# A change to a kernel

A Trainium2 kernel in raw Bass. Each change is traced through the code before it is run; then its result is given, and at the end why.

## The inputs

From the reference program:

~~~python
kernel_name = 'mk_cond_resid_d2_seqx_r4_1578d0'
~~~

The reference program's inputs, by name, type and shape:

~~~text
x: float32 [8, 256, 1024]
condB_coeff: float32 [8]
itok_B_0_23: int32 [8]
mask_Bx4096x4096_ik1: int32 [8, 1024, 1024]
L0_cond_W: float32 [1024, 1024]
L0_cond_b: float32 [1024]
L1_cond_W: float32 [1024, 1024]
L1_cond_b: float32 [1024]
L1_cond_lora_As: float32 [32, 1024, 16]
L1_cond_lora_Bs: float32 [32, 16, 1024]
~~~

## The kernel

This version passes the check below.

~~~python
from contextlib import ExitStack
import concourse.bass as bass
from concourse import mybir
ALU = mybir.AluOpType
ACT = mybir.ActivationFunctionType
F32 = mybir.dt.float32
F32R = mybir.dt.float32r
I32 = mybir.dt.int32
P = 128
BANK = 512
RING = 4
SCALING = 2.0
def cond_residual_two_layers(nc, x, coeff, slot_ids, mask, w0, b0, w1, b1, lora_a, lora_b, out):
    NB, T, D = x.shape
    SLOTS, _, R = lora_a.shape
    KT = D // P
    ST = T // P
    NH = D // BANK
    PAIR = BANK // T
    XG = KT // PAIR
    OG = ST * NH
    WCH = 4
    WG = 2 * KT
    W0C = D // WCH
    LR = 3 * 2 * R
    KS = LR + 2
    assert PAIR == 2 and ST == 2 and NH == 2 and XG == 4 and OG == 4 and LR == 96
    with ExitStack() as ctx:
        def sb(name, shape, dt):
            return ctx.enter_context(nc.sbuf_tensor(name, shape, dt))
        def sem(name):
            return ctx.enter_context(nc.semaphore(name))
        ident = sb("ident", [P, P], F32)
        coeff_all = sb("coeff_all", [P, NB], F32)
        coeff_pairs = sb("coeff_pairs", [P, NB, 2], F32)
        coeff_now = sb("coeff_now", [P, 2], F32)
        ids = sb("ids", [1, NB], I32)
        b0_rows = sb("b0_rows", [KT, P], F32)
        b0_cols = sb("b0_cols", [P, KT], F32)
        w_stage = sb("w_stage", [P, 2, D * W0C // P], F32)
        w0_t = sb("w0_t", [P, KT, D], F32)
        w1_hi = sb("w1_hi", [P, KT, D], F32R)
        w1_lo = sb("w1_lo", [P, KT, D], F32R)
        masks = sb("masks", [P, RING, D], I32)
        sums = masks[:].bitcast(F32)
        wc_hi = sb("wc_hi", [P, RING, D], F32R)
        wc_lo = sb("wc_lo", [P, RING, D], F32R)
        x_rows = sb("x_rows", [P, ST, D], F32)
        x_hi = sb("x_hi", [P, KT, T], F32R)
        x_lo = sb("x_lo", [P, KT, T], F32R)
        y_hi = sb("y_hi", [P, KT, T], F32R)
        y_lo = sb("y_lo", [P, KT, T], F32R)
        a_raw = sb("a_raw", [P, KT, R], F32)
        a_parts = sb("a_parts", [P, KT, 3, 2 * R], F32R)
        b_raw = sb("b_raw", [P, D], F32)
        b_stack = sb("b_stack", [P, D], F32R)
        h_stack = sb("h_stack", [P, T], F32R)
        z_rows = sb("z_rows", [P, OG, BANK], F32)
        y_ps = [ctx.enter_context(nc.psum_tensor(f"y_ps{j}", [P, BANK], F32)) for j in range(XG)]
        z_ps = [ctx.enter_context(nc.psum_tensor(f"z_ps{j}", [P, BANK], F32)) for j in range(2)]
        t_ps = [ctx.enter_context(nc.psum_tensor(f"t_ps{j}", [P, BANK], F32)) for j in range(2)]
        consts_in = sem("consts_in")
        ids_in = sem("ids_in")
        b1_in = sem("b1_in")
        x_half_in = [sem(f"x_half_in{j}") for j in range(2)]
        x_in = sem("x_in")
        w_in = [sem(f"w_in{j}") for j in range(3)]
        mask_in = [sem(f"mask_in{j}") for j in range(RING)]
        lora_in = sem("lora_in")
        z_out = [sem(f"z_out{g}") for g in range(OG)]
        ident_zero = sem("ident_zero")
        ident_done = sem("ident_done")
        pairs_done = sem("pairs_done")
        b1_done = sem("b1_done")
        ones_done = sem("ones_done")
        diag_done = sem("diag_done")
        lora_hi_done = sem("lora_hi_done")
        lora_lo_done = sem("lora_lo_done")
        b0_ps = sem("b0_ps")
        b0_done = sem("b0_done")
        wt_ps = sem("wt_ps")
        w0_left = sem("w0_left")
        w0_right = sem("w0_right")
        w1_hi_done = sem("w1_hi_done")
        w1_lo_done = sem("w1_lo_done")
        xt_ps = sem("xt_ps")
        x_hi_done = sem("x_hi_done")
        x_lo_done = sem("x_lo_done")
        coeff_set = sem("coeff_set")
        signed_done = sem("signed_done")
        sum_done = sem("sum_done")
        wc_hi_done = sem("wc_hi_done")
        wc_lo_done = sem("wc_lo_done")
        block_used = sem("block_used")
        y_full = sem("y_full")
        y_hi_done = sem("y_hi_done")
        y_lo_done = sem("y_lo_done")
        h_full = sem("h_full")
        h_hi_done = sem("h_hi_done")
        h_lo_done = sem("h_lo_done")
        z_full = sem("z_full")
        z_done = sem("z_done")
        x_v = x.rearrange("b (s p) d -> b p s d", p=P)
        mask_v = mask.rearrange("b (k p) o -> b k p o", p=P)
        out_v = out.rearrange("b (s p) (h n) -> b s h p n", p=P, n=BANK)
        w0_v = w0.rearrange("(a p) (q c) -> q p a c", p=P, c=W0C)
        w1_v = w1.rearrange("(h a p) (q c) -> h q p a c", p=P, h=NH, c=BANK)
        la_v = lora_a.rearrange("s (k p) r -> s p k r", p=P)
        stages = [w_stage[:, 0], w_stage[:, 1], z_rows[:].rearrange("p g n -> p (g n)")]
        w_chunks = [stages[j % 3].rearrange("p (a c) -> p a c", c=W0C if j < WCH else BANK) for j in range(2 * WCH)]
        t_bank = (0, 1, 1, 0)
        def need(eng, s, n):
            if not (isinstance(n, int) and n <= 0):
                eng.wait_ge(s, n)
        def weight_bank(j):
            if j < WG:
                return z_ps[j % 2]
            return (z_ps + t_ps)[j % 4] if j < WG + KT else y_ps[j % 4]
        def block_read(eng, b, k):
            if k < 0:
                b, k = b - 1, k + KT
            if isinstance(b, int) and b < 0:
                return
            if k == KT - 1:
                eng.wait_ge(y_full, XG * b + XG)
            else:
                eng.wait_ge(block_used, (KT - 1) * b + k + 1)
        block = ctx.enter_context(nc.Block())
        @block.sync
        def _(sp):
            def load_x(b):
                need(sp, xt_ps, XG * b)
                sp.dma_start(x_rows[:], x_v[bass.ds(b, 1)].rearrange("a p s d -> (a p) s d")).then_inc(x_in, 16)
            def load_mask(b, k):
                need(sp, wc_lo_done, KT * b + k - RING + 1)
                sp.dma_start(masks[:, k % RING, :],
                             mask_v[bass.ds(b, 1), k].rearrange("a p o -> (a p) o")).then_inc(mask_in[k % RING], 16)
            def load_weight(j):
                need(sp, wt_ps, 4 * (j - 2))
                src = w0_v[j] if j < WCH else w1_v[(j - WCH) // 2, (j - WCH) % 2]
                sp.dma_start(w_chunks[j], src).then_inc(w_in[j % 3], 16)
            def load_lora(b):
                slot = sp.value_load(ids[0:1, bass.ds(b, 1)], min_val=0, max_val=SLOTS - 1)
                need(sp, lora_lo_done, 4 * b)
                sp.dma_start(a_raw[:], la_v[bass.ds(slot, 1)].rearrange("a p k r -> (a p) k r")).then_inc(lora_in, 16)
                for j in range(6):
                    sp.dma_start(b_raw[j * R:(j + 1) * R, :],
                                 lora_b[bass.ds(slot, 1)].rearrange("a r o -> (a r) o")).then_inc(lora_in, 16)
            for h in range(2):
                sp.dma_start(x_rows[:, :, h * D // 2:(h + 1) * D // 2],
                             x_v[0][:, :, h * D // 2:(h + 1) * D // 2]).then_inc(x_half_in[h], 16)
            load_weight(0)
            load_mask(0, 0)
            load_weight(1)
            for k in range(1, RING):
                load_mask(0, k)
            load_weight(2)
            load_weight(3)
            load_mask(0, 4)
            load_mask(0, 5)
            load_weight(4)
            load_mask(0, 6)
            load_mask(0, 7)
            load_weight(5)
            load_mask(1, 0)
            sp.wait_ge(ids_in, 16)
            load_lora(0)
            load_x(1)
            load_weight(6)
            load_mask(1, 1)
            load_weight(7)
            for k in range(2, KT):
                load_mask(1, k)
            with sp.Fori(1, NB - 1) as b:
                load_lora(b)
                load_x(b + 1)
                for k in range(KT):
                    load_mask(b + 1, k)
            load_lora(NB - 1)
        @block.gpsimd
        def _(pool):
            pool.memset(ident[:], 0.0).then_inc(ident_zero, 1)
            pool.wait_ge(ident_zero, 1)
            pool.affine_select(out=ident[:], in_=ident[:], compare_op=ALU.not_equal, fill=1.0, base=0,
                               pattern=[[-1, P]], channel_multiplier=1).then_inc(ident_done, 1)
            pool.wait_ge(consts_in, 32)
            pool.tensor_scalar(coeff_pairs[:, :, 0], coeff_all[:], 2.0, None, ALU.mult).then_inc(pairs_done, 1)
            pool.tensor_scalar(coeff_pairs[:, :, 1], coeff_all[:], -1.0, None, ALU.mult).then_inc(pairs_done, 1)
            pool.wait_ge(ident_done, 1)
            def raise_diagonal(j):
                pool.wait_ge(w_in[j % 3], 16 * (j // 3 + 1))
                if j < WCH:
                    per = W0C // P
                    blocks = [w_chunks[j][:, j * per + n, n * P:(n + 1) * P] for n in range(per)]
                else:
                    h, q = divmod(j - WCH, 2)
                    blocks = [w_chunks[j][:, n, n * P:(n + 1) * P] for n in range(BANK // P)] if h == q else []
                for blk in blocks:
                    pool.tensor_tensor(blk, blk, ident[:], ALU.add).then_inc(diag_done, 1)
            for j in range(WCH):
                raise_diagonal(j)
            pool.wait_ge(diag_done, 8)
            pool.wait_ge(b1_in, 32)
            pool.tensor_copy(b_stack[LR:KS, :], b_raw[LR:KS, :]).then_inc(b1_done, 1)
            pool.wait_ge(b1_done, 1)
            pool.tensor_tensor(b_stack[LR:KS, :], b_raw[LR:KS, :], b_stack[LR:KS, :].bitcast(F32),
                               ALU.subtract).then_inc(b1_done, 1)
            pool.wait_ge(b1_done, 2)
            pool.tensor_copy(b_stack[LR:LR + 1, :], b_raw[LR:LR + 1, :]).then_inc(b1_done, 1)
            pool.wait_ge(b1_done, 3)
            for j in range(WCH, 2 * WCH):
                raise_diagonal(j)
            def lora_low(b):
                pool.wait_ge(lora_hi_done, 4 * (b + 1))
                for n in range(3):
                    pool.tensor_tensor(a_parts[:, :, n, R:2 * R], a_raw[:],
                                       a_parts[:, :, n, 0:R].bitcast(F32), ALU.subtract).then_inc(lora_lo_done, 1)
                pool.wait_ge(lora_lo_done, 4 * b + 3)
                pool.tensor_tensor(b_stack[4 * R:LR, :], b_raw[4 * R:LR, :],
                                   b_stack[4 * R:LR, :].bitcast(F32), ALU.subtract).then_inc(lora_lo_done, 1)
            with pool.Fori(0, NB) as b:
                lora_low(b)
        @block.tensor
        def _(pe):
            def weight_group(j):
                c, g = divmod(j, 4)
                if g == 0:
                    pe.wait_ge(w_in[c % 3], 16 * (c // 3 + 1))
                    pe.wait_ge(diag_done, (2, 4, 6, 8, 12, 12, 12, 16)[c])
                bank = weight_bank(j)
                if j < WG + 2:
                    need(pe, (w0_left, w0_right)[j % 2], j // 2)
                elif j < WG + 4:
                    pe.wait_ge(x_lo_done, XG)
                elif WG + KT <= j < WG + KT + 4:
                    pe.wait_ge(y_lo_done, PAIR * (j - WG - KT + 1))
                else:
                    pe.wait_ge(w1_lo_done, j - WG - 3)
                for n in range(4):
                    blk = (w_chunks[c][:, (g % 2) * 4 + n, (g // 2) * P:(g // 2 + 1) * P] if c < WCH
                           else w_chunks[c][:, n, g * P:(g + 1) * P])
                    ins = pe.transpose(bank[:, n * P:(n + 1) * P], blk, ident[:])
                ins.then_inc(wt_ps, 1)
            def x_group(b, g):
                if isinstance(b, int) and b == 0:
                    pe.wait_ge(x_half_in[g // 2], 16)
                elif g == 0:
                    pe.wait_ge(x_in, 16 * b)
                if isinstance(b, int) and b == 1 and g < 2:
                    pe.wait_ge(w1_lo_done, 7 + g)
                if g == 2:
                    pe.wait_ge(x_lo_done, XG * b + 2)
                if g == 3:
                    pe.wait_ge(x_lo_done, XG * b + 1)
                    need(pe, h_lo_done, b)
                bank = t_ps[t_bank[g]]
                for n in range(PAIR):
                    for s in range(ST):
                        ins = pe.transpose(bank[:, n * T + s * P:n * T + (s + 1) * P],
                                           x_rows[:, s, (PAIR * g + n) * P:(PAIR * g + n + 1) * P], ident[:])
                ins.then_inc(xt_ps, 1)
            def layer0_block(b, k):
                if k == 0:
                    pe.wait_ge(x_lo_done, XG * (b + 1))
                    need(pe, y_lo_done, KT * b)
                pe.wait_ge(wc_lo_done, KT * b + k + 1)
                for o in range(KT):
                    acc = y_ps[o // PAIR][:, (o % PAIR) * T:(o % PAIR + 1) * T]
                    for n, (w, xs) in enumerate(((wc_hi, x_hi), (wc_hi, x_lo), (wc_lo, x_hi))):
                        ins = pe.matmul(acc, w[:, k % RING, o * P:(o + 1) * P], xs[:, k, :],
                                        start=(k == 0 and o % PAIR == 0 and n == 0),
                                        stop=(k == KT - 1 and n == 2), skip_group_check=True)
                    if k == KT - 1 and o % PAIR == PAIR - 1:
                        ins.then_inc(y_full, 1)
                if k < KT - 1:
                    ins.then_inc(block_used, 1)
            def layer1_group(b, g, ks=range(KT), first=False):
                s, h = g % ST, g // ST
                if g == 0 and first:
                    pe.wait_ge(w1_lo_done, WG // 2)
                if g == 2 and first:
                    pe.wait_ge(w1_lo_done, WG)
                if ks[0] == 0:
                    need(pe, z_done, OG * b + g - 1)
                for k in ks:
                    if g == 0:
                        pe.wait_ge(y_lo_done, KT * b + k + 1)
                    for n, (ys, w) in enumerate(((y_hi, w1_hi), (y_hi, w1_lo), (y_lo, w1_hi))):
                        pe.matmul(z_ps[g % 2][:], ys[:, k, s * P:(s + 1) * P], w[:, k, h * BANK:(h + 1) * BANK],
                                  start=(k == 0 and n == 0), stop=False)
            def lora_hidden(b, first, last):
                if first:
                    pe.wait_ge(ones_done, 1)
                    pe.wait_ge(b1_done, 3)
                pe.wait_ge(lora_lo_done, 4 * (b + 1))
                if not last:
                    pe.wait_ge(x_lo_done, XG * (b + 1) + 1)
                for k in range(KT):
                    for n, ys in enumerate((y_hi, y_lo)):
                        ins = pe.matmul(t_ps[0][0:LR, 0:T], a_parts[:, k].rearrange("p n r -> p (n r)"), ys[:, k, :],
                                        start=(k == 0 and n == 0), stop=(k == KT - 1 and n == 1))
                ins.then_inc(h_full, 1)
            def close_group(b, g):
                s, h = g % ST, g // ST
                if g == 0:
                    pe.wait_ge(h_lo_done, b + 1)
                    pe.wait_ge(h_hi_done, b + 1)
                pe.matmul(z_ps[g % 2][:], h_stack[0:KS, s * P:(s + 1) * P], b_stack[0:KS, h * BANK:(h + 1) * BANK],
                          start=False, stop=True).then_inc(z_full, 1)
            def batch(b, first=False, last=False):
                for k in range(KT):
                    layer0_block(b, k)
                    if first:
                        for j in (range(2 * k + 6, 2 * k + 8) if k < 5 else range(4 * k - 4, 4 * k) if k < 7 else ()):
                            weight_group(j)
                if not last:
                    x_group(b + 1, 0)
                    x_group(b + 1, 1)
                layer1_group(b, 0, first=first)
                if first:
                    for j in range(24, 28):
                        weight_group(j)
                lora_hidden(b, first, last)
                layer1_group(b, 1, range(KT // 2))
                close_group(b, 0)
                if first:
                    for j in range(28, 32):
                        weight_group(j)
                layer1_group(b, 1, range(KT // 2, KT))
                close_group(b, 1)
                if not last:
                    x_group(b + 1, 2)
                    x_group(b + 1, 3)
                for g in (2, 3):
                    layer1_group(b, g, first=first)
                    close_group(b, g)
            pe.wait_ge(ident_done, 1)
            for g in range(XG):
                x_group(0, g)
            for j in range(4):
                weight_group(j)
            pe.wait_ge(consts_in, 32)
            pe.transpose(y_ps[0][:, 0:KT], b0_rows[:], ident[0:KT, 0:KT]).then_inc(b0_ps, 1)
            weight_group(4)
            weight_group(5)
            pe.wait_ge(b0_done, 1)
            batch(0, first=True)
            with pe.Fori(1, NB - 1) as b:
                batch(b)
            batch(NB - 1, last=True)
        @block.scalar
        def _(act):
            def set_coeff(b):
                need(act, signed_done, KT * b)
                act.activation(coeff_now[:], coeff_pairs[:, bass.ds(b, 1), :].rearrange("p a n -> p (a n)"),
                               ACT.Copy).then_inc(coeff_set, 1)
                act.wait_ge(coeff_set, b + 1)
            def signed_mask(b, k):
                act.wait_ge(mask_in[k % RING], 16 * (2 * b + k // RING + 1))
                act.activation(sums[:, k % RING, :], masks[:, k % RING, :], ACT.Identity,
                               bias=coeff_now[:, 1:2], scale=coeff_now[:, 0:1]).then_inc(signed_done, 1)
            def weights_high(b, k):
                act.wait_ge(sum_done, KT * b + k + 1)
                block_read(act, b, k - RING)
                act.activation(wc_hi[:, k % RING, :], sums[:, k % RING, :], ACT.Copy).then_inc(wc_hi_done, 1)
            def step(b, k, more=True):
                if k < KT - 1:
                    signed_mask(b, k + 1)
                elif more:
                    set_coeff(b + 1)
                    signed_mask(b + 1, 0)
                weights_high(b, k)
            def x_high(b, g):
                act.wait_ge(xt_ps, XG * b + g + 1)
                act.activation(x_hi[:, PAIR * g:PAIR * (g + 1), :], t_ps[t_bank[g]][:].rearrange(
                    "p (n t) -> p n t", n=PAIR), ACT.Copy).then_inc(x_hi_done, 1)
            def w0_left_copy(k):
                act.wait_ge(wt_ps, 2 * k + 1)
                act.activation(w0_t[:, k, 0:BANK], weight_bank(2 * k)[:], ACT.Copy).then_inc(w0_left, 1)
            def w1_high(j):
                act.wait_ge(wt_ps, j + 1)
                h, k = divmod(j - WG, KT)
                act.activation(w1_hi[:, k, h * BANK:(h + 1) * BANK], weight_bank(j)[:],
                               ACT.Copy).then_inc(w1_hi_done, 1)
            def y_high(b, g):
                act.wait_ge(y_full, XG * b + g + 1)
                for o in range(PAIR * g, PAIR * (g + 1)):
                    act.activation(y_hi[:, o, :], y_ps[g][:, (o % PAIR) * T:(o % PAIR + 1) * T], ACT.Identity,
                                   bias=b0_cols[:, o:o + 1]).then_inc(y_hi_done, 1)
            def h_high(b):
                act.wait_ge(h_full, b + 1)
                act.activation(h_stack[0:LR, :], t_ps[0][0:LR, 0:T], ACT.Copy, scale=SCALING).then_inc(h_hi_done, 1)
            def z_copy(b, g):
                act.wait_ge(z_full, OG * b + g + 1)
                need(act, z_out[g], 16 * b)
                act.activation(z_rows[:, g, :], z_ps[g % 2][:], ACT.Copy).then_inc(z_done, 1)
            def store(b, g):
                s, h = g % ST, g // ST
                act.wait_ge(z_done, OG * b + g + 1)
                act.dma_start(out_v[bass.ds(b, 1), s, h].rearrange("a p n -> (a p) n"),
                              z_rows[:, g, :]).then_inc(z_out[g], 16)
            def lora_high(b):
                act.wait_ge(lora_in, 16 * 7 * (b + 1))
                need(act, z_full, OG * b)
                for n in range(3):
                    act.activation(a_parts[:, :, n, 0:R], a_raw[:], ACT.Copy).then_inc(lora_hi_done, 1)
                act.activation(b_stack[0:LR, :], b_raw[0:LR, :], ACT.Copy).then_inc(lora_hi_done, 1)
            def batch(b, first=False, last=False):
                for k in range(0 if first else RING, KT):
                    step(b, k, not last and not first)
                    if first and k < KT - 2:
                        w0_left_copy(k + 2)
                    if first and k >= KT - 2:
                        for j in range(4 * k - 8, 4 * k - 4):
                            w1_high(j)
                    if k == RING + 1 and not first:
                        lora_high(b)
                for g in range(XG):
                    y_high(b, g)
                if not last:
                    x_high(b + 1, 0)
                    x_high(b + 1, 1)
                if first:
                    lora_high(b)
                    set_coeff(b + 1)
                    signed_mask(b + 1, 0)
                if not last:
                    step(b + 1, 0)
                    step(b + 1, 1)
                if first:
                    for j in range(24, 28):
                        w1_high(j)
                h_high(b)
                if first:
                    for j in range(28, 32):
                        w1_high(j)
                if not last:
                    step(b + 1, 2)
                z_copy(b, 0)
                store(b, 0)
                z_copy(b, 1)
                if not last:
                    x_high(b + 1, 2)
                    x_high(b + 1, 3)
                store(b, 1)
                if not last:
                    step(b + 1, 3)
                for g in (2, 3):
                    z_copy(b, g)
                    store(b, g)
            act.dma_start(coeff_all[:], coeff.rearrange("(a n) -> a n", a=1).to_broadcast([P, NB])).then_inc(consts_in, 16)
            act.dma_start(b0_rows[:], b0.rearrange("(k p) -> k p", p=P)).then_inc(consts_in, 16)
            act.dma_start(ids[:], slot_ids.rearrange("(a n) -> a n", a=1)).then_inc(ids_in, 16)
            for j in range(2):
                act.dma_start(b_raw[LR + j:LR + j + 1, :], b1.rearrange("(a n) -> a n", a=1)).then_inc(b1_in, 16)
            x_high(0, 0)
            x_high(0, 1)
            act.wait_ge(pairs_done, 2)
            set_coeff(0)
            x_high(0, 2)
            x_high(0, 3)
            signed_mask(0, 0)
            w0_left_copy(0)
            w0_left_copy(1)
            act.wait_ge(b0_ps, 1)
            act.activation(b0_cols[:], y_ps[0][:, 0:KT], ACT.Copy).then_inc(b0_done, 1)
            act.wait_ge(b0_done, 1)
            batch(0, first=True)
            with act.Fori(1, NB - 1) as b:
                batch(b)
            batch(NB - 1, last=True)
            for g in range(OG):
                act.wait_ge(z_out[g], 16 * NB)
        @block.vector
        def _(dve):
            def weights_sum(b, k):
                dve.wait_ge(signed_done, KT * b + k + 1)
                if isinstance(b, int) and b == 0:
                    dve.wait_ge(w0_left, k + 1)
                    dve.wait_ge(w0_right, k + 1)
                dve.tensor_tensor(sums[:, k % RING, :], sums[:, k % RING, :], w0_t[:, k, :],
                                  ALU.add).then_inc(sum_done, 1)
            def weights_low(b, k):
                dve.wait_ge(wc_hi_done, KT * b + k + 1)
                dve.wait_ge(sum_done, KT * b + k + 1)
                dve.tensor_tensor(wc_lo[:, k % RING, :], sums[:, k % RING, :],
                                  wc_hi[:, k % RING, :].bitcast(F32), ALU.subtract).then_inc(wc_lo_done, 1)
            def step(b, k, more=True):
                if k < KT - 1:
                    weights_sum(b, k + 1)
                elif more:
                    weights_sum(b + 1, 0)
                weights_low(b, k)
            def w0_right_copy(k):
                dve.wait_ge(wt_ps, 2 * k + 2)
                dve.tensor_copy(w0_t[:, k, BANK:D], weight_bank(2 * k + 1)[:]).then_inc(w0_right, 1)
            def x_low(b, g):
                dve.wait_ge(x_hi_done, XG * b + g + 1)
                dve.tensor_tensor(x_lo[:, PAIR * g:PAIR * (g + 1), :],
                                  t_ps[t_bank[g]][:].rearrange("p (n t) -> p n t", n=PAIR),
                                  x_hi[:, PAIR * g:PAIR * (g + 1), :].bitcast(F32),
                                  ALU.subtract).then_inc(x_lo_done, 1)
            def w1_low(j):
                dve.wait_ge(w1_hi_done, j - WG + 1)
                h, k = divmod(j - WG, KT)
                dve.tensor_tensor(w1_lo[:, k, h * BANK:(h + 1) * BANK], weight_bank(j)[:],
                                  w1_hi[:, k, h * BANK:(h + 1) * BANK].bitcast(F32),
                                  ALU.subtract).then_inc(w1_lo_done, 1)
            def y_low(b, g):
                dve.wait_ge(y_hi_done, KT * b + PAIR * (g + 1))
                for o in range(PAIR * g, PAIR * (g + 1)):
                    dve.scalar_tensor_tensor(out=y_lo[:, o, :], in0=y_ps[g][:, (o % PAIR) * T:(o % PAIR + 1) * T],
                                             scalar=b0_cols[:, o:o + 1], in1=y_hi[:, o, :].bitcast(F32),
                                             op0=ALU.add, op1=ALU.subtract).then_inc(y_lo_done, 1)
            def h_low(b):
                dve.wait_ge(h_hi_done, b + 1)
                dve.scalar_tensor_tensor(out=h_stack[2 * R:4 * R, :], in0=t_ps[0][2 * R:4 * R, 0:T], scalar=SCALING,
                                         in1=h_stack[2 * R:4 * R, :].bitcast(F32),
                                         op0=ALU.mult, op1=ALU.subtract).then_inc(h_lo_done, 1)
            def batch(b, first=False, last=False):
                for k in range(0 if first else RING, KT):
                    step(b, k, not last and not first)
                    if first and k < KT - 2:
                        w0_right_copy(k + 2)
                    if first and k >= KT - 2:
                        for j in range(4 * k - 8, 4 * k - 4):
                            w1_low(j)
                for g in range(XG):
                    y_low(b, g)
                if not last:
                    x_low(b + 1, 0)
                    x_low(b + 1, 1)
                    if first:
                        weights_sum(b + 1, 0)
                    step(b + 1, 0)
                    step(b + 1, 1)
                if first:
                    for j in range(24, 28):
                        w1_low(j)
                h_low(b)
                if first:
                    for j in range(28, 32):
                        w1_low(j)
                if not last:
                    step(b + 1, 2)
                    x_low(b + 1, 2)
                    x_low(b + 1, 3)
                    step(b + 1, 3)
            dve.memset(h_stack[LR:P, :].bitcast(F32), 1.0).then_inc(ones_done, 1)
            for g in range(XG):
                x_low(0, g)
            w0_right_copy(0)
            weights_sum(0, 0)
            w0_right_copy(1)
            dve.wait_ge(b0_done, 1)
            batch(0, first=True)
            with dve.Fori(1, NB - 1) as b:
                batch(b)
            batch(NB - 1, last=True)
def kernel(x, condB_coeff, itok_B_0_23, mask_Bx4096x4096_ik1, L0_cond_W, L0_cond_b, L1_cond_W, L1_cond_b,
           L1_cond_lora_As, L1_cond_lora_Bs):
    import numpy as np
    import concourse.bacc as bacc
    from concourse.bass_utils import run_bass_kernel_spmd
    nc = bacc.Bacc("TRN2", target_bir_lowering=False, num_devices=1, dynamic_dma_scratch_size=1024)
    given = {"x": x, "coeff": condB_coeff, "slot_ids": itok_B_0_23, "mask": mask_Bx4096x4096_ik1,
             "w0": L0_cond_W, "b0": L0_cond_b, "w1": L1_cond_W, "b1": L1_cond_b,
             "lora_a": L1_cond_lora_As, "lora_b": L1_cond_lora_Bs}
    arrays, args = {}, []
    for name, a in given.items():
        a = np.ascontiguousarray(a)
        arrays[f"in_{name}"] = a
        args.append(nc.dram_tensor(f"in_{name}", a.shape, mybir.dt.from_np(a.dtype), kind="ExternalInput").ap())
    args.append(nc.dram_tensor("out", arrays["in_x"].shape, F32, kind="ExternalOutput").ap())
    cond_residual_two_layers(nc, *args)
    result = run_bass_kernel_spmd(nc, [arrays], core_ids=[0])
    return result.results[0]["out"]
~~~

## The check

Each version is built for the chip and then run in the instruction-level simulator with its race detector on. The run must end, and the outputs must be finite and agree with the reference within bounds. A version can fail by a data race, a semaphore race, a deadlock, NaN or inf, wrong values, a read of memory that it has not written, or a refusal by the build. The simulator fills memory that was never written with NaN and refuses most reads of bytes that still belong to an earlier tile. The race detector takes semaphore waits and drains, with what follows from them, as order. Queue order serves between TensorE's matmuls and transposes, except in the row-tile case below; on another engine it does not order a compute instruction's write after an earlier compute instruction's read, whatever the distance. It also counts as data races, when nothing orders them, two engines on one PSUM bank and 32-partition quadrant, reads included; two matmuls from different row tiles of one tiling mode into one bank and quadrant; and two Pool instructions in which different Q7 cores both read or both write the same 16 partitions, the cores being counted from each operand's start partition. A wait on an engine's compute instruction covers its earlier compute instructions. Most reads of SBUF or PSUM bytes last written under another tensor's name are refused, padding included.

## Change 1, to the kernel above

~~~diff
--- before.py
+++ after.py
@@ -19,9 +19,8 @@
     PAIR = BANK // T
     XG = KT // PAIR
     OG = ST * NH
-    WCH = 4
     WG = 2 * KT
-    W0C = D // WCH
+    W1C = 2 * NH
     LR = 3 * 2 * R
     KS = LR + 2
     assert PAIR == 2 and ST == 2 and NH == 2 and XG == 4 and OG == 4 and LR == 96
@@ -37,7 +36,7 @@
         ids = sb("ids", [1, NB], I32)
         b0_rows = sb("b0_rows", [KT, P], F32)
         b0_cols = sb("b0_cols", [P, KT], F32)
-        w_stage = sb("w_stage", [P, 2, D * W0C // P], F32)
+        w_stage = sb("w_stage", [P, 2, 2 * D], F32)
         w0_t = sb("w0_t", [P, KT, D], F32)
         w1_hi = sb("w1_hi", [P, KT, D], F32R)
         w1_lo = sb("w1_lo", [P, KT, D], F32R)
@@ -62,9 +61,10 @@
         consts_in = sem("consts_in")
         ids_in = sem("ids_in")
         b1_in = sem("b1_in")
-        x_half_in = [sem(f"x_half_in{j}") for j in range(2)]
+        x_part_in = [sem(f"x_part_in{g}") for g in range(XG)]
         x_in = sem("x_in")
-        w_in = [sem(f"w_in{j}") for j in range(3)]
+        w0_in = [sem(f"w0_in{k}") for k in range(KT)]
+        w1_in = [sem(f"w1_in{c}") for c in range(W1C)]
         mask_in = [sem(f"mask_in{j}") for j in range(RING)]
         lora_in = sem("lora_in")
         z_out = [sem(f"z_out{g}") for g in range(OG)]
@@ -103,11 +103,13 @@
         x_v = x.rearrange("b (s p) d -> b p s d", p=P)
         mask_v = mask.rearrange("b (k p) o -> b k p o", p=P)
         out_v = out.rearrange("b (s p) (h n) -> b s h p n", p=P, n=BANK)
-        w0_v = w0.rearrange("(a p) (q c) -> q p a c", p=P, c=W0C)
+        w0_v = w0.rearrange("(a p) (q c) -> q p a c", p=P, c=P)
         w1_v = w1.rearrange("(h a p) (q c) -> h q p a c", p=P, h=NH, c=BANK)
         la_v = lora_a.rearrange("s (k p) r -> s p k r", p=P)
         stages = [w_stage[:, 0], w_stage[:, 1], z_rows[:].rearrange("p g n -> p (g n)")]
-        w_chunks = [stages[j % 3].rearrange("p (a c) -> p a c", c=W0C if j < WCH else BANK) for j in range(2 * WCH)]
+        w0_blocks = [stages[k // 2 % 3][:, k % 2 * D:(k % 2 + 1) * D].rearrange("p (a c) -> p a c", c=P)
+                     for k in range(KT)]
+        w1_chunks = [stages[(c + 1) % 3].rearrange("p (a c) -> p a c", c=BANK) for c in range(W1C)]
         t_bank = (0, 1, 1, 0)
         def need(eng, s, n):
             if not (isinstance(n, int) and n <= 0):
@@ -135,10 +137,12 @@
                 need(sp, wc_lo_done, KT * b + k - RING + 1)
                 sp.dma_start(masks[:, k % RING, :],
                              mask_v[bass.ds(b, 1), k].rearrange("a p o -> (a p) o")).then_inc(mask_in[k % RING], 16)
-            def load_weight(j):
-                need(sp, wt_ps, 4 * (j - 2))
-                src = w0_v[j] if j < WCH else w1_v[(j - WCH) // 2, (j - WCH) % 2]
-                sp.dma_start(w_chunks[j], src).then_inc(w_in[j % 3], 16)
+            def load_w0(k):
+                need(sp, wt_ps, 2 * (k // 2 * 2 - 4))
+                sp.dma_start(w0_blocks[k], w0_v[k]).then_inc(w0_in[k], 16)
+            def load_w1(c):
+                sp.wait_ge(wt_ps, 4 * (c + 2))
+                sp.dma_start(w1_chunks[c], w1_v[c // 2, c % 2]).then_inc(w1_in[c], 16)
             def load_lora(b):
                 slot = sp.value_load(ids[0:1, bass.ds(b, 1)], min_val=0, max_val=SLOTS - 1)
                 need(sp, lora_lo_done, 4 * b)
@@ -146,29 +150,29 @@
                 for j in range(6):
                     sp.dma_start(b_raw[j * R:(j + 1) * R, :],
                                  lora_b[bass.ds(slot, 1)].rearrange("a r o -> (a r) o")).then_inc(lora_in, 16)
-            for h in range(2):
-                sp.dma_start(x_rows[:, :, h * D // 2:(h + 1) * D // 2],
-                             x_v[0][:, :, h * D // 2:(h + 1) * D // 2]).then_inc(x_half_in[h], 16)
-            load_weight(0)
-            load_mask(0, 0)
-            load_weight(1)
-            for k in range(1, RING):
-                load_mask(0, k)
-            load_weight(2)
-            load_weight(3)
+            XC = D // XG
+            for g in range(XG):
+                sp.dma_start(x_rows[:, :, g * XC:(g + 1) * XC],
+                             x_v[0][:, :, g * XC:(g + 1) * XC]).then_inc(x_part_in[g], 16)
+                load_w0(g)
+                load_mask(0, g)
+            load_w0(4)
+            load_w0(5)
+            load_w0(6)
             load_mask(0, 4)
+            load_w0(7)
             load_mask(0, 5)
-            load_weight(4)
+            load_w1(0)
             load_mask(0, 6)
             load_mask(0, 7)
-            load_weight(5)
+            load_w1(1)
             load_mask(1, 0)
             sp.wait_ge(ids_in, 16)
             load_lora(0)
             load_x(1)
-            load_weight(6)
+            load_w1(2)
             load_mask(1, 1)
-            load_weight(7)
+            load_w1(3)
             for k in range(2, KT):
                 load_mask(1, k)
             with sp.Fori(1, NB - 1) as b:
@@ -187,19 +191,11 @@
             pool.tensor_scalar(coeff_pairs[:, :, 0], coeff_all[:], 2.0, None, ALU.mult).then_inc(pairs_done, 1)
             pool.tensor_scalar(coeff_pairs[:, :, 1], coeff_all[:], -1.0, None, ALU.mult).then_inc(pairs_done, 1)
             pool.wait_ge(ident_done, 1)
-            def raise_diagonal(j):
-                pool.wait_ge(w_in[j % 3], 16 * (j // 3 + 1))
-                if j < WCH:
-                    per = W0C // P
-                    blocks = [w_chunks[j][:, j * per + n, n * P:(n + 1) * P] for n in range(per)]
-                else:
-                    h, q = divmod(j - WCH, 2)
-                    blocks = [w_chunks[j][:, n, n * P:(n + 1) * P] for n in range(BANK // P)] if h == q else []
-                for blk in blocks:
-                    pool.tensor_tensor(blk, blk, ident[:], ALU.add).then_inc(diag_done, 1)
-            for j in range(WCH):
-                raise_diagonal(j)
-            pool.wait_ge(diag_done, 8)
+            for k in range(KT):
+                pool.wait_ge(w0_in[k], 16)
+                blk = w0_blocks[k][:, k, :]
+                pool.tensor_tensor(blk, blk, ident[:], ALU.add).then_inc(diag_done, 1)
+            pool.wait_ge(diag_done, KT)
             pool.wait_ge(b1_in, 32)
             pool.tensor_copy(b_stack[LR:KS, :], b_raw[LR:KS, :]).then_inc(b1_done, 1)
             pool.wait_ge(b1_done, 1)
@@ -208,8 +204,11 @@
             pool.wait_ge(b1_done, 2)
             pool.tensor_copy(b_stack[LR:LR + 1, :], b_raw[LR:LR + 1, :]).then_inc(b1_done, 1)
             pool.wait_ge(b1_done, 3)
-            for j in range(WCH, 2 * WCH):
-                raise_diagonal(j)
+            for c in (0, 3):
+                pool.wait_ge(w1_in[c], 16)
+                for n in range(4):
+                    blk = w1_chunks[c][:, n, n * P:(n + 1) * P]
+                    pool.tensor_tensor(blk, blk, ident[:], ALU.add).then_inc(diag_done, 1)
             def lora_low(b):
                 pool.wait_ge(lora_hi_done, 4 * (b + 1))
                 for n in range(3):
@@ -223,10 +222,18 @@
         @block.tensor
         def _(pe):
             def weight_group(j):
-                c, g = divmod(j, 4)
-                if g == 0:
-                    pe.wait_ge(w_in[c % 3], 16 * (c // 3 + 1))
-                    pe.wait_ge(diag_done, (2, 4, 6, 8, 12, 12, 12, 16)[c])
+                if j < WG:
+                    k, h = divmod(j, 2)
+                    src = [w0_blocks[k][:, 4 * h + n, :] for n in range(4)]
+                    if h == 0:
+                        pe.wait_ge(w0_in[k], 16)
+                        pe.wait_ge(diag_done, k + 1)
+                else:
+                    c, g = divmod(j - WG, 4)
+                    src = [w1_chunks[c][:, n, g * P:(g + 1) * P] for n in range(4)]
+                    if g == 0:
+                        pe.wait_ge(w1_in[c], 16)
+                        pe.wait_ge(diag_done, KT + (4, 4, 4, 8)[c])
                 bank = weight_bank(j)
                 if j < WG + 2:
                     need(pe, (w0_left, w0_right)[j % 2], j // 2)
@@ -237,13 +244,11 @@
                 else:
                     pe.wait_ge(w1_lo_done, j - WG - 3)
                 for n in range(4):
-                    blk = (w_chunks[c][:, (g % 2) * 4 + n, (g // 2) * P:(g // 2 + 1) * P] if c < WCH
-                           else w_chunks[c][:, n, g * P:(g + 1) * P])
-                    ins = pe.transpose(bank[:, n * P:(n + 1) * P], blk, ident[:])
+                    ins = pe.transpose(bank[:, n * P:(n + 1) * P], src[n], ident[:])
                 ins.then_inc(wt_ps, 1)
             def x_group(b, g):
                 if isinstance(b, int) and b == 0:
-                    pe.wait_ge(x_half_in[g // 2], 16)
+                    pe.wait_ge(x_part_in[g], 16)
                 elif g == 0:
                     pe.wait_ge(x_in, 16 * b)
                 if isinstance(b, int) and b == 1 and g < 2:
@@ -260,8 +265,9 @@
                                            x_rows[:, s, (PAIR * g + n) * P:(PAIR * g + n + 1) * P], ident[:])
                 ins.then_inc(xt_ps, 1)
             def layer0_block(b, k):
+                if k % PAIR == 0:
+                    pe.wait_ge(x_lo_done, XG * b + k // PAIR + 1)
                 if k == 0:
-                    pe.wait_ge(x_lo_done, XG * (b + 1))
                     need(pe, y_lo_done, KT * b)
                 pe.wait_ge(wc_lo_done, KT * b + k + 1)
                 for o in range(KT):
@@ -311,6 +317,8 @@
                 for k in range(KT):
                     layer0_block(b, k)
                     if first:
+                        if k < 2:
+                            x_group(0, k + 2)
                         for j in (range(2 * k + 6, 2 * k + 8) if k < 5 else range(4 * k - 4, 4 * k) if k < 7 else ()):
                             weight_group(j)
                 if not last:
@@ -335,10 +343,10 @@
                     layer1_group(b, g, first=first)
                     close_group(b, g)
             pe.wait_ge(ident_done, 1)
-            for g in range(XG):
+            for g in range(2):
                 x_group(0, g)
-            for j in range(4):
-                weight_group(j)
+                weight_group(2 * g)
+                weight_group(2 * g + 1)
             pe.wait_ge(consts_in, 32)
             pe.transpose(y_ps[0][:, 0:KT], b0_rows[:], ident[0:KT, 0:KT]).then_inc(b0_ps, 1)
             weight_group(4)
@@ -363,13 +371,16 @@
                 act.wait_ge(sum_done, KT * b + k + 1)
                 block_read(act, b, k - RING)
                 act.activation(wc_hi[:, k % RING, :], sums[:, k % RING, :], ACT.Copy).then_inc(wc_hi_done, 1)
-            def step(b, k, more=True):
+            def step(b, k, more=True, first=False):
+                if first and k == 0:
+                    weights_high(b, k)
                 if k < KT - 1:
                     signed_mask(b, k + 1)
                 elif more:
                     set_coeff(b + 1)
                     signed_mask(b + 1, 0)
-                weights_high(b, k)
+                if not (first and k == 0):
+                    weights_high(b, k)
             def x_high(b, g):
                 act.wait_ge(xt_ps, XG * b + g + 1)
                 act.activation(x_hi[:, PAIR * g:PAIR * (g + 1), :], t_ps[t_bank[g]][:].rearrange(
@@ -407,7 +418,9 @@
                 act.activation(b_stack[0:LR, :], b_raw[0:LR, :], ACT.Copy).then_inc(lora_hi_done, 1)
             def batch(b, first=False, last=False):
                 for k in range(0 if first else RING, KT):
-                    step(b, k, not last and not first)
+                    step(b, k, not last and not first, first)
+                    if first and k < 2:
+                        x_high(0, k + 2)
                     if first and k < KT - 2:
                         w0_left_copy(k + 2)
                     if first and k >= KT - 2:
@@ -426,6 +439,7 @@
                     signed_mask(b + 1, 0)
                 if not last:
                     step(b + 1, 0)
+                if not last and not first:
                     step(b + 1, 1)
                 if first:
                     for j in range(24, 28):
@@ -434,6 +448,7 @@
                 if first:
                     for j in range(28, 32):
                         w1_high(j)
+                    step(b + 1, 1)
                 if not last:
                     step(b + 1, 2)
                 z_copy(b, 0)
@@ -454,13 +469,11 @@
             for j in range(2):
                 act.dma_start(b_raw[LR + j:LR + j + 1, :], b1.rearrange("(a n) -> a n", a=1)).then_inc(b1_in, 16)
             x_high(0, 0)
-            x_high(0, 1)
             act.wait_ge(pairs_done, 2)
             set_coeff(0)
-            x_high(0, 2)
-            x_high(0, 3)
             signed_mask(0, 0)
             w0_left_copy(0)
+            x_high(0, 1)
             w0_left_copy(1)
             act.wait_ge(b0_ps, 1)
             act.activation(b0_cols[:], y_ps[0][:, 0:KT], ACT.Copy).then_inc(b0_done, 1)
@@ -485,12 +498,15 @@
                 dve.wait_ge(sum_done, KT * b + k + 1)
                 dve.tensor_tensor(wc_lo[:, k % RING, :], sums[:, k % RING, :],
                                   wc_hi[:, k % RING, :].bitcast(F32), ALU.subtract).then_inc(wc_lo_done, 1)
-            def step(b, k, more=True):
+            def step(b, k, more=True, first=False):
+                if first and k == 0:
+                    weights_low(b, k)
                 if k < KT - 1:
                     weights_sum(b, k + 1)
                 elif more:
                     weights_sum(b + 1, 0)
-                weights_low(b, k)
+                if not (first and k == 0):
+                    weights_low(b, k)
             def w0_right_copy(k):
                 dve.wait_ge(wt_ps, 2 * k + 2)
                 dve.tensor_copy(w0_t[:, k, BANK:D], weight_bank(2 * k + 1)[:]).then_inc(w0_right, 1)
@@ -519,7 +535,9 @@
                                          op0=ALU.mult, op1=ALU.subtract).then_inc(h_lo_done, 1)
             def batch(b, first=False, last=False):
                 for k in range(0 if first else RING, KT):
-                    step(b, k, not last and not first)
+                    step(b, k, not last and not first, first)
+                    if first and k < 2:
+                        x_low(0, k + 2)
                     if first and k < KT - 2:
                         w0_right_copy(k + 2)
                     if first and k >= KT - 2:
@@ -533,6 +551,7 @@
                     if first:
                         weights_sum(b + 1, 0)
                     step(b + 1, 0)
+                if not last and not first:
                     step(b + 1, 1)
                 if first:
                     for j in range(24, 28):
@@ -541,16 +560,17 @@
                 if first:
                     for j in range(28, 32):
                         w1_low(j)
+                    step(b + 1, 1)
                 if not last:
                     step(b + 1, 2)
                     x_low(b + 1, 2)
                     x_low(b + 1, 3)
                     step(b + 1, 3)
             dve.memset(h_stack[LR:P, :].bitcast(F32), 1.0).then_inc(ones_done, 1)
-            for g in range(XG):
-                x_low(0, g)
+            x_low(0, 0)
             w0_right_copy(0)
             weights_sum(0, 0)
+            x_low(0, 1)
             w0_right_copy(1)
             dve.wait_ge(b0_done, 1)
             batch(0, first=True)
~~~

### Trace

**Step 1, the diff by hunk.** Here D=1024, T=256, KT=8, XG=4, WG=16.
- Constants: `WCH` and `W0C` go; `W1C`=4. `w_stage` stays [128, 2, 2048].
- Semaphores: `x_part_in` (4), `w0_in` (8), `w1_in` (4) replace 2+3.
- Views: `w0_v` in 128-column blocks; `w0_blocks`, `w1_chunks` over three stages (third is `z_rows`).
- SP: `load_w0`, `load_w1`, new load order.
- Pool: one diagonal add per W0 block, four each for W1 chunks 0 and 3.
- PE: `weight_group` sources and waits; `x_group(0, 2..3)` moves into batch 0; the `x_lo_done` wait is split per pair.
- ACT and DVE: `step(0,0)` reordered, x groups 2 and 3 moved, `step(1,1)` moved after W1 groups 28..31.

**Step 2, shapes and layout.** `w0_v[k]` is [128, 8, 128], element w0[a·128+p, k·128+c]. `w0_blocks[k]` is 1024 columns viewed as 8×128. Group j=2k+h transposes rows 4h..4h+3 into columns h·512.. of `w0_t[:, k]`, matching left copy `2*k` and right copy `2*k + 1`. The diagonal block is a=k, which is `w0_blocks[k][:, k, :]`. For W1, old chunks 4 and 7 had h==q; these are c=0 and c=3. Content agrees.

**Step 3, stage reuse.** W0 pairs 0,1 / 2,3 / 4,5 / 6,7 use stages 0/1/2/0; W1 chunks 0..3 use 1/2/0/1.
- `load_w0(6)` and `load_w0(7)` wait for wt_ps 2·(6−4)=4, meaning groups 0..3, all reads of blocks 0 and 1. `load_w0(4)` needs 0; `z_rows` is fresh.
- `load_w1(0)`: 8, blocks 0..3 read. `load_w1(1)`: 12, blocks 4 and 5 read. `load_w1(2)`: 16, blocks 6 and 7 read. `load_w1(3)`: 20, chunk 0 (groups 16..19) read.

Are Pool's writes included? Group 2k waits `diag_done` k+1, and chunk 0 waits 12, so the transposes follow them. For c=3 the wait is 16, the full total 8+8. `z_copy(0,0)` writes `z_rows` only after z_full, and groups 20..23 precede that close on PE.

**Step 4, DMA semaphores.** Each W0 or W1 load owns its semaphore, waited at 16. `x_part_in[g]` covers columns 256g..256g+255, exactly what `x_group(0,g)` reads. `mask_in[0]` gets its second load only after wc_lo_done 1, so two loads never share a count. The total is 29 DMA-related plus 32 others, 61, under 256.

**Step 5, PSUM for x.** `t_bank` is (0,1,1,0). Could `x_group(0,2)` overwrite bank 1 while group 1 is being read? It waits x_lo_done 2; `x_low(0,1)` follows `x_hi_done` 2, so both readers are done. `x_group(0,3)` waits 1 and owns bank 0. Groups 18 and 19, which use the t banks, wait `x_lo_done, XG` = 4. Groups 16 and 17 wait w0_left/w0_right 8. `x_group(1,0)` and `(1,1)` wait w1_lo_done 7 and 8, which cover groups 22 and 23. These readers are all fenced.

**Step 6, startup schedule.** PE: x0, groups 0,1, x1, groups 2,3, b0 transpose, groups 4,5, wait b0_done. ACT: x_high 0, coefficient, mask 0, left 0, x_high 1, left 1, b0. DVE: x_low 0, right 0, sum 0, x_low 1, right 1, wait b0_done. Group 2 needs w0_left 1, available without x group 1. Group 4 needs w0_left 2, and left 1 needs wt_ps 3. No cycle.

**Step 7, batch 0, k=0 and 1.** `layer0_block(0,0)` needs wc_lo_done 1. Would x_high 2 block it? ACT issues `weights_high(0,0)`, then mask 1, then x_high 2, while DVE runs `weights_low(0,0)` first. So block 0 runs, then `x_group(0,2)` raises xt_ps to 3. DVE's `weights_sum(0,1)` needs signed_done 2 and both halves at 2, already given. Left/right 2 need wt_ps 5 and 6, which PE issued before the batch. Groups 6,7 need counts 3. At k=1 the weights of block 1 need sum_done 2, then `x_group(0,3)` gives 4; `weights_sum(0,2)` needs halves at 3. `w0_left_copy(3)` waits wt_ps 7, issued after block 0. The circle suspected here does not exist, because each x copy stands behind its own step's high and low.

**Step 8, middle and last trips.** Blocks k=2,4,6 wait x_lo_done 2,3,4 and read pairs 1,2,3; odd k uses the same pair. Groups 12..15 need blocks 6 and 7; SP gives these after wc_lo_done 1. Mask 5 needs wc_lo 2; `load_w1(0)` needs wt_ps 8, reached after block 0; masks 6,7 need 3,4; `load_w1(1)` needs 12, reached after block 2; mask (1,0) needs 5. Groups 16..19 come at k=5, where chunk 0 can be present. ACT copies them at k=6 after `weights_high(0,6)`, which frees block 6; groups 20..23 then wait w1_lo 1..4. No cycle. `load_x(1)` waits xt_ps 4, reached at k=1.

**Step 9, later batches.** The old full `x_lo_done` wait at k=0 is gone. Who relied on it? The y bank guard `y_lo_done, KT * b` remains. The overwrite of bank 0 by `x_group(b+1,0)` and by the last `lora_hidden` follows k=6's wait for 4b+4. `x_high(b+1,0)` overwrites x_hi only after `y_high` saw the last y_full. In the loop, `XG * b + k // PAIR + 1` tracks the same counts.

**Step 10, moved `step(1,1)`.** PE needs W1 copies, lora and y data for groups 24..31, not wc_lo of batch 1. SP passes `load_w1(3)` with wt_ps 20 and mask (1,1) with wc_lo 6. Pool adds chunk 3's diagonal, then runs `lora_low`. DVE and ACT moved the step to the same place. `weights_sum(1,2)` needs signed_done 11, which `step(1,1)` on ACT supplies. Mask (1,3) needs wc_lo 8, already there; mask (1,5) needs 10, after `step(1,1)`, and is used later.

**Step 11, same-engine hazards.** `weights_low(0,0)` still waits `sum_done` 1 and `wc_hi_done` 1. The DVE writes for x go to separate slices. `weights_sum` for b=0 keeps its w0_left/w0_right waits. `set_coeff(1)` waits signed_done 8, covering the reads of `coeff_now`. Pool's new adds all start at partition 0 with 128 partitions, so each core keeps its own 16; the Trainium skill's GPSIMD page gives core k partitions 16k..16k+15. The shifted-start b1 operations stay bracketed by waits on diag_done 8 and b1_done 3.

**Step 12, weighing.** No fault follows from the printed lines. The riskiest new access is `x_group(0,2)` writing t_ps[1] inside batch 0; `pe.wait_ge(x_lo_done, XG * b + 2)` closes it. Next is the split wait for x data, closed by `XG * b + k // PAIR + 1`. The forecast is a pass.

Verdict before the run: it passes the check (chance of passing: 91 in 100).

### Result

The version passed the check.

## Why change 1 passed

A near version deadlocked:

~~~text
DeadlockException: Deadlock detected!
simulate(): machine quiescent with 14 timeline(s) still parked — deadlock:
  Core 0: DVE waits for ACT, ACT waits for PE, PE waits for DVE.
  The program has branches, so an instruction said to be still to come may never run.
  Core 0: DVE is stuck at I-2185 (TensorTensor, kernel.py:494): signed_done (Sem148) is 10 and must be >= 11. ACT I-1767 (Activation, kernel.py:368) would add 1, but comes 4 instructions after I-1759, where ACT is stuck; 13 more instructions would add to it.
  Core
~~~

From that version to this one:

~~~diff
--- before.py
+++ after.py
@@ -552,4 +552,5 @@
                         weights_sum(b + 1, 0)
                     step(b + 1, 0)
+                if not last and not first:
                     step(b + 1, 1)
                 if first:
~~~

The easiest place to break was the end of batch 0, where `step(1, 1)` moves past the W1 groups. On ACT, `signed_mask(1, 2)` now comes after `w1_high(28)` to `w1_high(31)`. DVE's `weights_sum(1, 2)` waits for `signed_done` 8+2+1 = 11, so it must move at least past `w1_low(24)` to `w1_low(27)` and `h_low(0)`, which PE needs before groups 28 to 31 can finish. `if not last and not first:` in DVE's `batch` keeps the early `step(b + 1, 1)` out of batch 0, and the later call under `if first:` runs it once.

The near version lacks that line. DVE therefore meets `weights_sum(1, 2)` before `w1_low(24)` and `h_low(0)`. The message shows `signed_done` at 10: eight from batch 0 plus `signed_mask(1, 0)` and `signed_mask(1, 1)`. ACT's supplier I-1767 is 4 instructions after I-1759, which fits `w1_high(28)`, waiting for `wt_ps` 29.

The message is cut before it names PE's instruction. By the code, PE likely stands in `close_group(0, 0)` at `pe.wait_ge(h_lo_done, b + 1)`, ahead of groups 28 to 31. Only `h_low(0)`, behind DVE's stuck instruction, raises that count.

The deciding rule comes from the code: each engine's waits stand in its own issue order, so the supplier of a count must not lie behind work that needs something the waiting engine issues after that wait.

On a chip. No chip run of this version is shown, and a pass in the simulator leaves that open.

The trace in hindsight. The forecast was right. Step 10 decided it: "`weights_sum(1,2)` needs signed_done 11, which `step(1,1)` on ACT supplies", together with the remark that DVE and ACT moved the step to the same place. It did not trace what one-sided movement would do through `h_lo_done`, and step 12 ranked `x_group(0,2)` as the riskiest access instead.

Step 8 is false in one detail: "Groups 12..15 need blocks 6 and 7; SP gives these after wc_lo_done 1". SP issues `load_w0(6)` before `load_mask(0, 4)`, behind `wt_ps` 4; of the two, only `load_w0(7)` follows the `wc_lo_done` 1 wait. The conclusion is unaffected.

The pass settles for the simulator that the startup and SP orders of steps 6 to 8 form no cycle.

To carry over. When a step that both produces and consumes cross-engine counts is moved past other work on one engine, check that its partner step on the other engine moves past the matching work, and that the old call is excluded on the same branch.
